# Moving the residual store ahead of the shared-expert phase, taking the shared-expert sum from PSUM on ScalarE, and accumulating it into the output by DMA

A Trainium2 kernel in raw Bass, reviewed for correctness before it was run.

## The reference

~~~python
import numpy as np
import jax
import jax.numpy as jnp
def _softmax(x, axis=-1):
    return jax.nn.softmax(x, axis=axis)
def _gelu(x):
    return jax.nn.gelu(x, approximate=True)
def _silu(x):
    return jax.nn.silu(x)
def _sigmoid(x):
    return jax.nn.sigmoid(x)
def _layernorm(x, axis=-1, eps=1e-05):
    m = jnp.mean(x, axis=axis, keepdims=True)
    v = jnp.var(x, axis=axis, keepdims=True)
    return (x - m) / jnp.sqrt(v + eps)
def _scatter_add(tgt, idx, src, axis=0):
    return tgt.at[idx].add(src)
def _segment_sum(src, seg, n):
    return jax.ops.segment_sum(src, seg, n)
kernel_name = 'mk_xattn_ffn_d1_seqx_r4_575066'
def setup_inputs(seed: int=0):
    np.random.seed(seed)
    _w = jnp.asarray
    def _rec_inputs():
        import jax
        import jax.numpy as jnp
        _rk = jax.random.key(seed)
        x = 7.22e-05 + 1 * jax.random.normal(jax.random.fold_in(_rk, 1), (4, 1024, 256), jnp.float32)
        _lenS = 1024 - jax.random.randint(jax.random.fold_in(_rk, 7), (4,), 0, max(1, 1024 // 4) + 1, jnp.int32)
        _lenS2 = 64 - jax.random.randint(jax.random.fold_in(_rk, 8), (4,), 0, max(1, 64 // 4) + 1, jnp.int32)
        _ctx_768P = jax.random.normal(jax.random.fold_in(_rk, 11), (4, 16, 192), jnp.float32)
        _ctx_768c = jax.random.dirichlet(jax.random.fold_in(_rk, 511), 0.3 * jnp.ones((16,), jnp.float32), (4, 64))
        _ctx_768t = jnp.einsum('bsk,bkd->bsd', _ctx_768c, _ctx_768P)
        _ctx_768t = _ctx_768t * jax.lax.rsqrt(jnp.mean(jnp.square(_ctx_768t)) + 1e-12) * 0.953939
        ctx_768 = -0.000191848 + 0.999787 * (_ctx_768t + 0.3 * jax.random.normal(jax.random.fold_in(_rk, 611), (4, 64, 192), jnp.float32))
        return (x, ctx_768)
    x, ctx_768 = _rec_inputs()
    def _L0_xattn_setup():
        import jax, jax.numpy as jnp
        import numpy as np
        NUM_HEADS = 16
        CLAMP = 10000.0
        key = jax.random.key(seed)
        ks = jax.random.split(key, 8)
        B, Nq, Nkv, Cq, Ckv = (4, 512, 512, 256, 192)
        s_q = 1.0 / np.sqrt(Cq)
        s_kv = 1.0 / np.sqrt(Ckv)
        return {'query': jax.random.normal(ks[0], (B, Nq, Cq), jnp.float32), 'key_value': jax.random.normal(ks[1], (B, Nkv, Ckv), jnp.float32), 'Wq': jax.random.normal(ks[2], (Cq, Cq), jnp.float32) * s_q, 'bq': jnp.zeros((Cq,), jnp.float32), 'Wk': jax.random.normal(ks[3], (Ckv, Cq), jnp.float32) * s_kv, 'bk': jnp.zeros((Cq,), jnp.float32), 'Wv': jax.random.normal(ks[4], (Ckv, Cq), jnp.float32) * s_kv, 'bv': jnp.zeros((Cq,), jnp.float32), 'Wo': jax.random.normal(ks[5], (Cq, Cq), jnp.float32) * s_q, 'bo': jnp.zeros((Cq,), jnp.float32)}
    _L0_xattn_all = _L0_xattn_setup()
    _L0_xattn_in = {k: v for k, v in _L0_xattn_all.items() if k in ('Wq', 'bq', 'Wk', 'bk', 'Wv', 'bv', 'Wo', 'bo')}
    del _L0_xattn_all
    def _L0_ffn_setup():
        import jax, jax.numpy as jnp
        import numpy as np
        E = 8
        TOP_K = 2
        SCALE = 1.0
        def _swiglu(x, wg, wu, wd):
            gate = jax.nn.silu(x @ wg.T)
            up = x @ wu.T
            return gate * up @ wd.T
        key = jax.random.key(seed)
        ks = jax.random.split(key, 8)
        B, L, D, H = (2, 512, 256, 512)
        s = 0.02
        return {'x': jax.random.normal(ks[0], (B, L, D), jnp.float32), 'gate_w': jax.random.normal(ks[1], (E, D), jnp.float32) * s, 'sh_gate': jax.random.normal(ks[2], (H, D), jnp.float32) * s, 'sh_up': jax.random.normal(ks[3], (H, D), jnp.float32) * s, 'sh_down': jax.random.normal(ks[4], (D, H), jnp.float32) * s, 'eg': jax.random.normal(ks[5], (E, H, D), jnp.float32) * s, 'eu': jax.random.normal(ks[6], (E, H, D), jnp.float32) * s, 'ed': jax.random.normal(ks[7], (E, D, H), jnp.float32) * s}
    _L0_ffn_all = _L0_ffn_setup()
    _L0_ffn_in = {k: v for k, v in _L0_ffn_all.items() if k in ('gate_w', 'sh_gate', 'sh_up', 'sh_down', 'eg', 'eu', 'ed')}
    del _L0_ffn_all
    return {'x': x, 'ctx_768': ctx_768, 'L0_xattn_Wq': _L0_xattn_in['Wq'], 'L0_xattn_bq': _L0_xattn_in['bq'], 'L0_xattn_Wk': _L0_xattn_in['Wk'], 'L0_xattn_bk': _L0_xattn_in['bk'], 'L0_xattn_Wv': _L0_xattn_in['Wv'], 'L0_xattn_bv': _L0_xattn_in['bv'], 'L0_xattn_Wo': _L0_xattn_in['Wo'], 'L0_xattn_bo': _L0_xattn_in['bo'], 'L0_ffn_gate_w': _L0_ffn_in['gate_w'], 'L0_ffn_sh_gate': _L0_ffn_in['sh_gate'], 'L0_ffn_sh_up': _L0_ffn_in['sh_up'], 'L0_ffn_sh_down': _L0_ffn_in['sh_down'], 'L0_ffn_eg': _L0_ffn_in['eg'], 'L0_ffn_eu': _L0_ffn_in['eu'], 'L0_ffn_ed': _L0_ffn_in['ed']}
def reference(x, ctx_768, L0_xattn_Wq, L0_xattn_bq, L0_xattn_Wk, L0_xattn_bk, L0_xattn_Wv, L0_xattn_bv, L0_xattn_Wo, L0_xattn_bo, L0_ffn_gate_w, L0_ffn_sh_gate, L0_ffn_sh_up, L0_ffn_sh_down, L0_ffn_eg, L0_ffn_eu, L0_ffn_ed):
    import jax
    import jax.numpy as jnp
    def _L0_xattn_ref(query, key_value, Wq, bq, Wk, bk, Wv, bv, Wo, bo):
        import jax, jax.numpy as jnp
        import numpy as np
        NUM_HEADS = 16
        CLAMP = 10000.0
        B, Nq, Cq = query.shape
        Nkv = key_value.shape[1]
        H = NUM_HEADS
        D = Cq // H
        scale = D ** (-0.5)
        q = (query @ Wq + bq).reshape(B, Nq, H, D).transpose(0, 2, 1, 3)
        k = (key_value @ Wk + bk).reshape(B, Nkv, H, D).transpose(0, 2, 1, 3)
        v = (key_value @ Wv + bv).reshape(B, Nkv, H, D).transpose(0, 2, 1, 3)
        attn = jnp.einsum('bhqd,bhkd->bhqk', q, k) * scale
        attn = jnp.clip(attn, -CLAMP, CLAMP)
        attn = jax.nn.softmax(attn, axis=-1)
        attn = jnp.where(jnp.any(jnp.isnan(attn)), jnp.asarray(1.0 / Nkv, attn.dtype), attn)
        x = jnp.einsum('bhqk,bhkd->bqhd', attn, v).reshape(B, Nq, Cq)
        return x @ Wo + bo
    def _L0_ffn_ref(x, gate_w, sh_gate, sh_up, sh_down, eg, eu, ed):
        import jax, jax.numpy as jnp
        import numpy as np
        E = 8
        TOP_K = 2
        SCALE = 1.0
        def _swiglu(x, wg, wu, wd):
            gate = jax.nn.silu(x @ wg.T)
            up = x @ wu.T
            return gate * up @ wd.T
        B, L, D = x.shape
        T = B * L
        xf = x.reshape(T, D)
        shared = _swiglu(xf, sh_gate, sh_up, sh_down)
        router_logits = xf @ gate_w.T
        router_probs = jax.nn.softmax(router_logits.astype(jnp.float32), axis=-1)
        w, idx = jax.lax.top_k(router_probs, TOP_K)
        w = w / jnp.sum(w, axis=-1, keepdims=True)
        w = w.astype(x.dtype)
        comb = jnp.zeros((T, E), dtype=x.dtype).at[jnp.arange(T)[:, None], idx].add(w)
        g = jax.nn.silu(jnp.einsum('td,ehd->teh', xf, eg))
        u = jnp.einsum('td,ehd->teh', xf, eu)
        eo = jnp.einsum('teh,edh->ted', g * u, ed)
        routed = jnp.einsum('ted,te->td', eo, comb)
        out = shared + SCALE * routed
        return out.reshape(B, L, D)
    x = x + _L0_xattn_ref(_layernorm(x, axis=-1), ctx_768, L0_xattn_Wq, L0_xattn_bq, L0_xattn_Wk, L0_xattn_bk, L0_xattn_Wv, L0_xattn_bv, L0_xattn_Wo, L0_xattn_bo)
    x = x + _L0_ffn_ref(_layernorm(x, axis=-1), L0_ffn_gate_w, L0_ffn_sh_gate, L0_ffn_sh_up, L0_ffn_sh_down, L0_ffn_eg, L0_ffn_eu, L0_ffn_ed)
    return x
_drawn_inputs = setup_inputs
def setup_inputs(seed=0):
    import zlib
    import numpy as np
    out = dict(_drawn_inputs(seed))
    spreads = {'L0_xattn_bq': (0.0, 0.34),
     'L0_xattn_bk': (0.0, 0.8),
     'L0_xattn_bv': (0.0, 0.1),
     'L0_xattn_bo': (0.0, 0.1)}
    factors = {'L0_ffn_gate_w': 4.356,
     'L0_ffn_sh_gate': 2.757,
     'L0_ffn_sh_up': 2.734,
     'L0_ffn_sh_down': 2.733,
     'L0_ffn_eg': 3.819,
     'L0_ffn_eu': 3.755,
     'L0_ffn_ed': 3.764}
    for name, (base, spread) in spreads.items():
        noise = np.random.default_rng([zlib.crc32(name.encode()), seed]).standard_normal(out[name].shape)
        drawn = base * np.exp(spread * noise) if base else spread * noise
        out[name] = jnp.asarray(drawn.astype(out[name].dtype))
    for name, factor in factors.items():
        out[name] = (out[name] * factor).astype(out[name].dtype)
    return out
~~~

## The kernel before

This version passed the check below.

Parts that the change does not touch are left out, as marked.

~~~python
from contextlib import ExitStack
import concourse.bass as bass
from concourse import mybir
ALU = mybir.AluOpType
ACT = mybir.ActivationFunctionType
AX = mybir.AxisListType
F32 = mybir.dt.float32
F16 = mybir.dt.float16
I32 = mybir.dt.int32
P = 128
RSQRT_LINKS = 12
MAGIC = 1597463007.0
def build(nc, x, ctx_t, wq, bq, wk, bk, wv, bv, wo, bo, gate_t, w_all, out):
    B, N, C = x.shape
    CK, BK = ctx_t.shape
    KV = BK // B
    E = w_all.shape[0] // 3 - 1
    HD = 16
    D = C // HD
    HF = C // P
    HH = HD // HF
    F = w_all.shape[2] // HF
    FC = F // P
    T = B * N
    NT = T // P
    GT = 4
    GC = GT * P
    NG = NT // GT
    UT = 2
    UC = UT * P
    NU = NT // UT
    UB = NU // B
    JP = 4
    CLIP = 10000.0 * D ** 0.5
    SCALE = D ** -0.5
    EPS = 1e-5
    TOP = 2
    NBIG = (TOP * T - E * (2 * P - 1) + 2 * P - 1) // (2 * P)
    NS = TOP * NT + E - 1
    NSM = NS - 2 * NBIG
    NSL = NBIG + NSM
    NGB = 6
    PICKS = TOP * NT
    PC = 16
    assert NT == 2 * PC and PC * P <= 2048
    FS = FC * NG
    FSX = FC * NGB
    RW = C + E
    RT = 4
    XB = 4
    NBUF = 6
    PB = 3
    FB = 6
    OW = 2 * D + 2
    RP = P // RT
    x_tiles = x.rearrange("b n c -> (b n) c").rearrange("(t p) c -> p t c", p=P)
    out_tiles = out[0:T, :].rearrange("(t p) c -> p t c", p=P)
    with ExitStack() as ctx:
        def sb(name, shape, dt):
            return ctx.enter_context(nc.sbuf_tensor(name, shape, dt))
        def sem(name):
            return ctx.enter_context(nc.semaphore(name))
        bank = [ctx.enter_context(nc.psum_tensor(f"bank{i}", [P, 512], F32)) for i in range(8)]
        x_sb = sb("x_sb", [P, NT, C], F32)
        qx = sb("qx", [P, 2, HF, T], F16)
        w_sh = sb("w_sh", [P, 3, 2, 1024], F16)
# ... lines 67 to 90 left out
        h_sp = stage_w[:, NBUF * C:NBUF * C + 3 * F].bitcast(F16).rearrange("p (r s n) -> p r s n", r=3, s=2)
        ht = stage_w[:, 3072:4096].bitcast(F16).rearrange("p (r s f t) -> p r s f t", r=2, s=2, f=FC)
        rows_d = nc.dram_tensor("rows_d", (T, RW), F32, kind="Internal").ap()
        ident = sb("ident", [P, P], F16)
# ... lines 95 to 166 left out
        p_l = carve([PB, 4, 512], F16)
        r_sum = carve([UT, HD], F32)
        o_f = carve([2, UT, C], F32)
        o_t = carve([2, UT, 2, HF, P], F16)
        used[0] = loads_from
        o_hl = carve([2, UT, 2, C], F16)
        assert used[0] <= loads_to
        x2 = carve([2, GT, C], F32)
# ... lines 175 to 264 left out
        st_clipped = sem("st_clipped")
        st_ready = sem("st_ready")
        exp_ready = sem("exp_ready")
        ph_ready = sem("ph_ready")
        pl_ready = sem("pl_ready")
        pv_ready = sem("pv_ready")
        norm_link = sem("norm_link")
        of_ready = sem("of_ready")
        oh_ready = sem("oh_ready")
        ol_ready = sem("ol_ready")
        ot_got = [sem("ot_got0"), sem("ot_got1")]
        y_ready = sem("y_ready")
        y_added = sem("y_added")
        rstd_ready = sem("rstd_ready")
        x2_ready = sem("x2_ready")
        x2h_ready = sem("x2h_ready")
        x2l_ready = sem("x2l_ready")
        x2t_got = [sem(f"x2t_got{i}") for i in range(XB)]
        lg_ready = sem("lg_ready")
        lg_copied = sem("lg_copied")
        route_link = sem("route_link")
        route_exp = sem("route_exp")
        route_in = sem("route_in")
        w_hi = sem("w_hi")
        w_lo = [sem(f"w_lo{i}") for i in range(4)]
        gu_ready = sem("gu_ready")
        silu_ready = sem("silu_ready")
        hf_ready = sem("hf_ready")
        hh_ready = sem("hh_ready")
        hl_ready = sem("hl_ready")
        down_used = sem("down_used")
        ffn_added = sem("ffn_added")
        out_stored = sem("out_stored")
        x2_stored = [sem(f"x2_stored{i}") for i in range(XB)]
        pick_ready = sem("pick_ready")
        count_ready = sem("count_ready")
        place_ready = sem("place_ready")
        hot_ready = sem("hot_ready")
        map_filled = sem("map_filled")
        x2p_ready = sem("x2p_ready")
        x2c_ready = sem("x2c_ready")
        x_got = [sem(f"x_got{i}") for i in range(NBUF)]
        y_out = [sem(f"y_out{i}") for i in range(NBUF)]
        xt_got = [sem(f"xt_got{i}") for i in range(NBUF)]
        sp_up = sem("sp_up")
        sp_silu = sem("sp_silu")
        sp_h = sem("sp_h")
        sp_hh = sem("sp_hh")
        sp_hl = sem("sp_hl")
        sp_used = sem("sp_used")
        sp_ht_copied = sem("sp_ht_copied")
        sp_down = sem("sp_down")
        sp_y = sem("sp_y")
        sp_w = sem("sp_w")
        sp_w_mul = sem("sp_w_mul")
        wt_ready = sem("wt_ready")
        wt_stored = sem("wt_stored")
        block = ctx.enter_context(nc.Block())
        N_CONST = 28
        N_K, N_Q, N_V = 5, 3, 9
        CHAIN_OF = (1, 2, 2, 2, 3, 3, 3, 3)
        SCORED = (0, 0, 8, 18, 29, 40, 48, 56)
        MAX_BANK = (6, 6, 6, 6, 6, 6, 7, 6)
        def run_units(body, drain):
            for u in range(NU + drain):
                body(u)
        big = [(n + 1) * NBIG // NSL > n * NBIG // NSL for n in range(NSL)]
        rank_of = [sum(big[:n]) if big[n] else n - sum(big[:n]) for n in range(NSL)]
        steps = [(n, st) for n in range(NSL) for st in range(2 if big[n] else 1)]
        NK = len(steps)
# ... lines 335 to 345 left out
        def same_kind(n, back):
            return next(o for o in range(NSL) if big[o] == big[n] and rank_of[o] == rank_of[n] - back)
        def is_big(k):
            return big[steps[k][0]]
        GATE_STEP = (4, 4, 5, 6, 7, 8, 9, 10)
        LN2_STEP = {1: 3, 2: 4, 4: 5, 5: 6, 6: 7}
        LN2_FIRST = 5
        SPLITS_IN = (0, 0, 0, 1, 0, 0, 0, 1, 1, 1, 1, 1, 1, 1, 1, 1, 1, 1, 1, 1, 1, 1, 1, 0, 0, 0, 0,
                     1, 1, 1, 2, 2)
        N_EARLY, LATE_STEP = 17, 27
        W_ORDER = (7, 8, 9, 10, 11, 12, 4, 0, 1, 2, 3, 5, 6, 13, 14, 15, 16, 17, 18, 19, 20, 21, 22, 23)
# ... lines 357 to 379 left out
        def _(sp):
            def load_x(g):
                sp.dma_start(x_sb[:, g * GT:(g + 1) * GT, :],
                             x_tiles[:, g * GT:(g + 1) * GT, :]).then_inc(x_loaded[g], 16)
            sp.dma_start(ctx_a, ctx_t[0:P, :]).then_inc(k_loaded, 16)
# ... lines 385 to 412 left out
            for v in range(NU):
                sp.wait_ge(ol_ready, v + 1)
                if v >= 2:
                    sp.wait_ge(y_ready, v - 1)
                for t in range(UT):
                    sp.dma_start_transpose(o_t[:, v % 2, t].rearrange("p s h q -> p (s h) q"),
                                           o_hl[:, v % 2, t].rearrange("p s c -> p (s c)")
# ... lines 420 to 434 left out
            for g in range(2, NG):
                transpose_x2(g)
                store_x2(g)
                if g >= 5 and g < NG - 1:
                    load_w(g + 2)
            for q in range(9, 3 * (E + 1)):
# ... lines 441 to 454 left out
        def _(pool):
# ... lines 456 to 505 left out
            def add_bo(n):
                xg = x_sb[:, bass.ts(n, GT), :]
                pool.tensor_tensor(xg, xg, bo_bc.unsqueeze(1).to_broadcast([P, GT, C]),
                                   ALU.add).then_inc(bo_added, 1)
# ... lines 510 to 545 left out
            def unit(u):
                if u == 1:
                    low_weight(1)
                for r in range(RT):
                    if r == 3 and known(u, 2):
                        v = u - 2
                        pool.wait_ge(oh_ready, v + 1)
                        if v >= 2:
                            pool.wait_ge(ot_got[v % 2], 16 * UT * (v // 2))
                        pool.tensor_tensor(o_hl[:, v % 2, :, 1], o_f[:, v % 2], o_hl[:, v % 2, :, 0],
                                           ALU.subtract).then_inc(ol_ready, 1)
                    if known(u, 0):
                        k = RT * u + r
                        pool.wait_ge(ph_ready, k + 1)
                        if u >= PB:
                            pool.wait_ge(pv_ready, u - PB + 1)
                        pool.tensor_tensor(p_l[:, u % PB, r], p_f[:, k % FB], p_h[:, u % PB, r],
                                           ALU.subtract).then_inc(pl_ready, 1)
            run_units(unit, 2)
            def gather(n):
                for r, i in zip(buffers(n), columns(n)):
                    if rank_of[n] >= 2:
                        pool.wait_ge(xt_got[r], 16 * uses(n))
                        pool.wait_ge(sp_w, same_kind(n, 2) + 1)
                    pool.indirect_dma_start(
                        out=gathered(r), out_offset=None, in_=rows_d,
                        in_offset=bass.IndirectOffsetOnAxis(ap=map_i[:, 0, i:i + 1], axis=0)).then_inc(x_got[r], 16)
            def scatter(n):
                pool.wait_ge(sp_y, n + 1)
                if n == 0:
                    pool.wait_ge(out_stored, 16 * (NG + 1))
                else:
                    for r in buffers(n - 1):
                        pool.wait_ge(y_out[r], 16 * (uses(n - 1) + 1))
                for r, i in zip(buffers(n), columns(n)):
                    pool.indirect_dma_start(
                        out=out, out_offset=bass.IndirectOffsetOnAxis(ap=map_i[:, 1, i:i + 1], axis=0),
                        in_=y_sb[:, r], in_offset=None, compute_op=ALU.add).then_inc(y_out[r], 16)
            def store_out(g):
                pool.wait_ge(ffn_added, g + 1)
                pool.dma_start(out_tiles[:, g * GT:(g + 1) * GT, :],
                               x_sb[:, g * GT:(g + 1) * GT, :]).then_inc(out_stored, 16)
            AHEAD = 3
            stored = 0
            for q in range(3, 3 * (E + 1), 2):
                if q == N_EARLY + 4:
                    pool.dma_start(out[T:T + P, :], x_sb[:, 0, :]).then_inc(out_stored, 16)
                    pool.wait_ge(place_ready, 1)
                    pool.wait_ge(wt_stored, 16)
                    for r in range(XB):
                        pool.wait_ge(x2_stored[r], 16 * (NG // XB))
                    pool.wait_ge(gu_ready, FSX)
                    for n in range(AHEAD):
                        gather(n)
                low_weight(q)
                while FC * stored + 7 <= step_of_split(q - 3):
                    store_out(stored)
                    stored += 1
            for g in range(stored, NG):
                store_out(g)
            for n in range(NSL):
                if n + AHEAD < NSL:
                    gather(n + AHEAD)
                if n >= 2:
                    scatter(n - 2)
            for n in range(NSL - 2, NSL):
                scatter(n)
        @block.scalar
        def _(act):
            def project_inputs():
                for hf in range(HF):
                    act.wait_ge(k_ready, hf + 1)
                    act.activation(k_f[:, hf], bank[hf][:, 0:BK], ACT.Identity, bias=bk_c[:, hf:hf + 1],
                                   accum_out=q_sum[:, NG * HF + hf:NG * HF + hf + 1]).then_inc(k_copied, 1)
                act.wait_ge(q_loaded, 16 * N_Q)
                act.copy(wq_hl[:, 0], wq_f).then_inc(wq_hi, 1)
                act.wait_ge(bo_ready, 1)
                act.copy(bo_bc, bank[7][:, 0:C]).then_inc(bo_copied, 1)
                act.wait_ge(const_ready, N_CONST)
            def normal(n):
# ... lines 626 to 628 left out
                for i in range(GT):
                    t = GT * n + i
                    ins = act.activation(xn[:, n % 2, i], x_sb[:, t, :], ACT.Identity,
                                         scale=rstd2[:, t:t + 1], bias=shift2[:, t:t + 1])
                ins.then_inc(xn_ready, 1)
                act.wait_ge(xn_ready, n + 1)
                if n >= 2:
                    act.wait_ge(xt_ready, n - 1)
                act.copy(xn_h[:, n % 2], xn[:, n % 2]).then_inc(xnh_ready, 1)
            def copy_xt(n):
                act.wait_ge(xt_ready, n + 1)
                if n >= 2:
                    act.wait_ge(q_ready, HF * (n - 1))
                for a in range(2):
                    act.copy(xn_t[:, n % 2, :, :, bass.ts(a, 2 * P)].rearrange("p s h (i t) -> p i s h t", i=2),
                             bank[a][:, :].bitcast(F16).rearrange("p (i s h t) -> p i s h t", i=2, s=2, h=HF)
                             ).then_inc(xt_copied, 1)
            def query(n):
# ... lines 647 to 652 left out
                for hf in range(HF):
                    act.wait_ge(qf_ready, HF * n + hf + 1)
                    act.copy(qx[:, 0, hf, bass.ts(n, GC)], q_f[:, n % 2, hf]).then_inc(qh_ready, 1)
            def copy_v(b):
                act.wait_ge(v_ready, b + 1)
                act.copy(v_f[:, b], bank[7][:, 0:C]).then_inc(v_copied, 1)
            normal(0)
            project_inputs()
# ... lines 661 to 671 left out
            def split_hi(q):
                w = weight_of(q)
                act.wait_ge(w_loaded[q % 4], 16 * (q // 4 + 1))
                act.copy(w[:, 0], w_stage[:, q % 4, :]).then_inc(w_hi, 1)
            def exps(u, r):
                k = RT * u + r
# ... lines 678 to 681 left out
            def cast_p(u, r):
                k = RT * u + r
                act.wait_ge(exp_ready, k + 1)
                if u >= PB:
                    act.wait_ge(pv_ready, u - PB + 1)
                act.copy(p_h[:, u % PB, r], p_f[:, k % FB]).then_inc(ph_ready, 1)
            def copy_x2(g):
                act.wait_ge(x2p_ready, g + 1)
                for a in range(2):
                    act.copy(qx[:, :, :, g * GC + a * 2 * P:g * GC + (a + 1) * 2 * P].rearrange(
                        "p s h (i t) -> p i s h t", i=2),
                             bank[g + (a if g == 0 else 2 * a)][:, :].bitcast(F16).rearrange(
                                 "p (i s h t) -> p i s h t", i=2, s=2, h=HF)).then_inc(x2c_ready, 1)
            def norm2(g):
# ... lines 696 to 698 left out
                for i in range(GT):
                    t = GT * g + i
                    ins = act.activation(x2[:, g % 2, i], x_sb[:, t, :], ACT.Identity,
                                         scale=rstd2[:, t:t + 1], bias=shift2[:, t:t + 1])
                ins.then_inc(x2_ready, 1)
# ... lines 704 to 706 left out
                if g >= XB:
# ... lines 708 to 711 left out
                    act.wait_ge(x2_stored[g % XB], 16)
                act.copy(x2_hl[g % XB][:, :, 0], x2[:, g % 2]).then_inc(x2h_ready, 1)
            def unit(u):
                if known(u, 0):
# ... lines 716 to 721 left out
                if known(u, 2):
                    v = u - 2
                    act.wait_ge(of_ready, v + 1)
                    if v >= 2:
                        act.wait_ge(ot_got[v % 2], 16 * UT * (v // 2))
                    act.copy(o_hl[:, v % 2, :, 0], o_f[:, v % 2]).then_inc(oh_ready, 1)
                if known(u, 0):
                    cast_p(u, RT - 1)
# ... lines 730 to 732 left out
                if u == NU - 1:
                    norm2(0)
                if u == NU:
                    norm2(1)
            def shared_step(k):
                hc = k % FC
                act.wait_ge(gu_ready, k + 1)
                if k >= 3:
                    act.wait_ge(hf_ready, k - 2)
                act.activation(g_f[:, k % 3], bank[hc % 2][:, :], ACT.Silu).then_inc(silu_ready, 1)
                if k == 0:
                    copy_x2(1)
                if k in LN2_STEP:
                    norm2(LN2_STEP[k])
                if k == 15:
                    act.wait_ge(route_in, 1)
                    act.activation(w2[:, :], w2[:, :], ACT.Exp).then_inc(route_exp, 1)
                if k == LATE_STEP:
                    act.wait_ge(place_ready, 1)
                    act.wait_ge(wt_stored, 16)
                for w in splits_of(k):
                    if w == 6:
                        act.wait_ge(y_ready, NU)
                    if w == 8:
                        act.wait_ge(x2l_ready, NG)
                        for r in range(XB):
                            act.wait_ge(x2t_got[r], 16 * GT * x2_by_dma(r))
                            act.wait_ge(x2_stored[r], 16 * (NG // XB))
                    split_hi(w + 3)
                act.wait_ge(hf_ready, k + 1)
                if k >= 3:
                    act.wait_ge(down_used, k - 2)
                act.copy(h_h[:, k % 3], bank[2 + hc % 2][:, :]).then_inc(hh_ready, 1)
            run_units(unit, 2)
            norm2(2)
            act.wait_ge(pl_ready, RT * NU)
            for k in range(FS):
                shared_step(k)
            weights_split(act)
            def slot_step(k):
                if k < NK:
                    act.wait_ge(sp_up, k + 1)
                    if k >= 2:
                        act.wait_ge(sp_h, k - 1)
                    act.activation(act_g[:, k % 2], bank[k % 2][:, :], ACT.Silu).then_inc(sp_silu, 1)
                if k >= 1 and not is_big(k - 1):
                    m = rank_of[steps[k - 1][0]]
                    act.wait_ge(sp_used, k)
                    if m >= 2:
                        act.wait_ge(sp_down, m - 1)
                    act.copy(ht[:, m % 2], bank[4][:, :].bitcast(F16).rearrange(
                        "p (s f t) -> p s f t", s=2, f=FC)).then_inc(sp_ht_copied, 1)
                if k < NK:
                    act.wait_ge(sp_h, k + 1)
                    if k >= 3:
                        act.wait_ge(sp_used, k - 2)
                    act.copy(h_sp[:, k % 3, 0], h_f[:, k % 2]).then_inc(sp_hh, 1)
            for k in range(NK + 1):
                slot_step(k)
        @block.vector
        def _(dve):
            links = [0]
            def link(ins):
                links[0] += 1
                ins.then_inc(dve_link, 1)
                dve.wait_ge(dve_link, links[0])
            def moments1(g):
                dve.wait_ge(x_loaded[g], 16)
                for i in range(GT):
                    ins = dve.bn_stats(stats1[:, GT * g + i], x_sb[:, GT * g + i, :])
                link(ins)
                for i in range(GT):
# ... lines 805 to 877 left out
            def normalise(v):
                dve.wait_ge(pv_ready, v + 1)
                for t in range(UT):
                    ins = dve.reciprocal(r_sum[:, t].rearrange("p (j h) -> p j h", h=2),
                                         bank[4 + t][:, 0:HD // 2 * OW].rearrange(
# ... lines 883 to 885 left out
                if v >= 2:
                    dve.wait_ge(ol_ready, v - 1)
                for t in range(UT):
                    ins = dve.tensor_tensor(
                        o_f[:, v % 2, t].rearrange("p (j h d) -> p j h d", j=HD // 2, h=2),
# ... lines 891 to 901 left out
            def residual(v):
                dve.wait_ge(y_ready, v + 1)
                if v == 0:
                    dve.wait_ge(bo_added, NG)
                xu = x_sb[:, bass.ts(v, UT), :]
                dve.tensor_tensor(xu, xu, bank[6][:, :].rearrange("p (t c) -> p t c", t=UT),
                                  ALU.add).then_inc(y_added, 1)
            def moments(v):
                dve.wait_ge(y_added, v + 1)
                for t in range(UT):
                    link2(dve.bn_stats(stats[:, v % 2, t], x_sb[:, UT * v + t, :]), False)
            def mean_and_variance(v):
                dve.wait_ge(ln2_link, seen2[0])
                for t in range(UT):
                    link2(dve.bn_aggr(mv2[:, UT * v + t], stats[:, v % 2, t]), False)
            def split_lo(q):
                if q % 2 == 0:
# ... lines 919 to 1087 left out
                dve.wait_ge(map_filled, PICKS // PC)
                halves, upper, extra, token = map_f[:, 0:2], map_f[:, 2], map_f[:, 3], map_f[:, 4]
                link3(dve.tensor_reduce(halves, bank[6][:, 0:4 * NS].rearrange("p (k h n) -> p h n k", k=TOP, h=2),
                                        AX.X, ALU.add))
                link3(dve.tensor_scalar(upper, halves[:, 1], 0.5, float(PC * P), ALU.is_gt, ALU.mult))
                link3(dve.tensor_tensor(token, halves[:, 0], halves[:, 1], ALU.add))
                link3(dve.tensor_tensor(token, token, upper, ALU.add))
                link3(dve.tensor_scalar(extra, token, 0.5, dump_row[:, 0:1], ALU.is_lt, ALU.mult))
                link3(dve.scalar_tensor_tensor(out=map_i[:, 1], in0=token, scalar=-1.0, in1=extra,
                                               op0=ALU.add, op1=ALU.add))
                dve.tensor_scalar(map_i[:, 0], token, -1.0, 0.0, ALU.add, ALU.max).then_inc(place_ready, 1)
            def hidden_low(k):
                dve.wait_ge(hh_ready, k + 1)
                if k >= 3:
                    dve.wait_ge(down_used, k - 2)
                dve.tensor_tensor(h_l[:, k % 3], bank[2 + k % FC % 2][:, :], h_h[:, k % 3],
                                  ALU.subtract).then_inc(hl_ready, 1)
            def shared_step(k):
                n, hc = divmod(k, FC)
                dve.wait_ge(silu_ready, k + 1)
                dve.tensor_tensor(bank[2 + hc % 2][:, :], bank[2 + hc % 2][:, :], g_f[:, k % 3],
                                  ALU.mult).then_inc(hf_ready, 1)
                if k >= 1:
                    hidden_low(k - 1)
                if k == 1:
                    rows_of(NU - 1)
                if k == 2:
                    scale_guess2(slice(LN2_FIRST * GT, NT))
                if k == 3:
                    scale_and_shift2(slice(LN2_FIRST * GT, NT))
                for g in range(NG):
                    if k == GATE_STEP[g] + 1:
                        take_logits(g)
                if hc == 1 and n > 0:
                    add_shared(n - 1)
                if k - 1 in LN2_STEP:
                    low_half(LN2_STEP[k - 1])
                if k == 11:
                    best_first()
                if k == 12:
                    best_second()
                if k == 13:
                    two_picked()
                if k == 15:
                    weights()
                if k == 16:
                    runs_of_experts()
                if k == 17:
                    kinds_of_slots()
                if k == 18:
                    places_in_experts()
                if k == 19:
                    places()
                if k == 20:
                    for r in range(XB):
                        dve.wait_ge(x2t_got[r], 16 * GT * x2_by_dma(r))
                        dve.wait_ge(x2_stored[r], 16 * (NG // XB))
                if 20 <= k < 24:
                    one_hot(k - 20)
                if k == 24:
                    experts_of_slots()
                if k == 26:
                    read_map()
                for w in splits_of(k):
                    split_lo(w + 3)
            def add_shared(n):
                dve.wait_ge(down_used, FC * (n + 1))
                for i in range(GT // 2):
                    xt = x_sb[:, GT * n + 2 * i:GT * n + 2 * i + 2, :]
                    ins = dve.tensor_tensor(xt, xt, bank[4 + i][:, :].rearrange("p (t c) -> p t c", t=2), ALU.add)
                ins.then_inc(ffn_added, 1)
            run_units(unit, 4)
            for k in range(FS):
                shared_step(k)
            hidden_low(FS - 1)
            add_shared(NG - 1)
            def lane_weights(n):
                at = rank_of[n] if big[n] else NBIG + rank_of[n]
                r = buffers(n)
                for a in r:
                    dve.wait_ge(x_got[a], 16 * (uses(n) + 1))
                held = (xg_big[:, r[0]:r[0] + 2] if big[n] else xg_small[:, r[0] - 4:r[0] - 3])[:, :, C:RW]
                dve.tensor_tensor(pick_w[:, r[0]:r[-1] + 1], held,
                                  slot_1h[:, at:at + 1, :].to_broadcast([P, len(r), E]), ALU.mult).then_inc(sp_w_mul, 1)
                dve.wait_ge(sp_w_mul, n + 1)
                dve.tensor_reduce(lane_w[:, r[0]:r[-1] + 1], pick_w[:, r[0]:r[-1] + 1], AX.X,
                                  ALU.add).then_inc(sp_w, 1)
            def slot_step(k):
                if k < NK:
                    dve.wait_ge(sp_silu, k + 1)
                    if k >= 2:
                        dve.wait_ge(sp_hh, k - 1)
                    dve.tensor_tensor(h_f[:, k % 2], bank[2 + k % 2][:, :], act_g[:, k % 2],
                                      ALU.mult).then_inc(sp_h, 1)
                if k >= 2 and last_step[steps[k - 2][0]] == k - 2:
                    n = steps[k - 2][0]
                    r = buffers(n)
                    if big[n]:
                        dve.wait_ge(sp_used, k - 1)
                    else:
                        dve.wait_ge(sp_down, rank_of[n] + 1)
                    if rank_of[n] >= 2:
                        for a in r:
                            dve.wait_ge(y_out[a], 16 * uses(n))
                    dve.wait_ge(sp_w, n + 1)
                    for t, a in enumerate(r):
                        ins = dve.tensor_scalar(y_sb[:, a], bank[5 + n % 3][:, bass.ts(t, C)],
                                                lane_w[:, a:a + 1], None, ALU.mult)
                    ins.then_inc(sp_y, 1)
                if k < NK:
                    dve.wait_ge(sp_hh, k + 1)
                    dve.tensor_tensor(h_sp[:, k % 3, 1], h_f[:, k % 2], h_sp[:, k % 3, 0],
                                      ALU.subtract).then_inc(sp_hl, 1)
                if k < NK and steps[k][1] == 0:
                    lane_weights(steps[k][0])
            for k in range(NK + 2):
                slot_step(k)
        @block.tensor
        def _(pe):
# ... lines 1207 to 1225 left out
            THREE = ((0, 0), (0, 1), (1, 0))
            def row_scores(js):
                for j in js:
                    t, hf = divmod(j, HF)
                    n, i = divmod(t, GT)
                    if i == 0 and hf == 0:
                        pe.wait_ge(kblk_ready, HF * (n * B // NG + 1))
                    pe.wait_ge(qh_ready, HF * n + hf + 1)
# ... lines 1234 to 1265 left out
            def query(n):
# ... lines 1267 to 1269 left out
                for hf in range(HF):
                    if n > 0:
                        pe.wait_ge(qf_ready, HF * (n - 1) + hf + 1)
                    for i, (a, c) in enumerate(THREE):
                        for cc in range(HF):
                            ins = mm(bank[2 + hf][:, :], wq_hl[:, a, cc, bass.ts(hf, P)], xn_t[:, n % 2, c, cc],
                                     i == 0 and cc == 0, i == 2 and cc == HF - 1)
                            if (i, cc) == (2, HF - 1):
                                ins.then_inc(q_ready, 1)
# ... lines 1279 to 1294 left out
            def scores(u):
# ... lines 1296 to 1299 left out
                for hf in range(HF):
                    for i, (a, c) in enumerate(THREE):
                        for r in range(RT):
                            rows = slice(r * RP, (r + 1) * RP)
                            ins = mm(bank[r][:, bass.ts(hf, UC)],
                                     k_blk[rows, a, u // UB, hf, 2 * r:2 * r + 2, :].rearrange("p h k -> p (h k)"),
                                     qx[rows, c, hf, bass.ts(u, UC)], hf == 0 and i == 0, False)
                            if hf == HF - 1 and i == 2:
                                ins.then_inc(st_scored, 1)
            def subtract_max(u, r):
# ... lines 1310 to 1316 left out
            def weigh(u, r):
                if r == 0 and u == 0:
                    pe.wait_ge(smax_used, HF * NT)
                    pe.wait_ge(vblk_ready, 4)
                if r == 0 and u > 0:
                    pe.wait_ge(of_ready, u)
                par, b = u % PB, u // UB
                pe.wait_ge(pl_ready, RT * u + r + 1)
                for hf in range(HF):
                    j = RT * hf + r
                    for t in range(UT):
                        c = slice(hf * UC + t * P, hf * UC + t * P + P)
                        o = bank[4 + t][:, j * OW:j * OW + OW]
# ... lines 1330 to 1345 left out
            def project(u):
                pe.wait_ge(ot_got[u % 2], 16 * UT * (u // 2 + 1))
                if u == 0:
                    pe.wait_ge(proj_split, 2)
                    pe.wait_ge(mt_copied, NG)
                if u >= 1:
                    pe.wait_ge(y_added, u)
                for t in range(UT):
                    for i, (a, c) in enumerate(THREE):
                        for hf in range(HF):
                            ins = mm(bank[6][:, bass.ts(t, C)], o_t[:, u % 2, t, c, hf],
                                     wo_hl[:, a, hf], t == 0 and i == 0 and hf == 0, i == 2 and hf == HF - 1)
                ins.then_inc(y_ready, 1)
            def x2_transposed(g):
# ... lines 1360 to 1363 left out
            def gate(g):
                x2_transposed(g)
                if g < 2:
                    pe.wait_ge(y_added, NU)
                    pe.wait_ge(rstd_ready, 2)
                else:
                    pe.wait_ge(lg_copied, g - 1)
                for t in range(GT):
                    for c in range(2):
                        for hf in range(HF):
                            ins = mm(bank[6 + g % 2][:, bass.ts(t, 2 * E)], qx[:, c, hf, bass.ts(GT * g + t, P)],
                                     gate_hl[:, hf].rearrange("p s e -> p (s e)"), t == 0 and c == 0 and hf == 0,
                                     c == 1 and hf == HF - 1)
                ins.then_inc(lg_ready, 1)
            def unit(u):
# ... lines 1379 to 1402 left out
            def fill_map(c):
# ... lines 1404 to 1406 left out
                for j in range(PC):
                    ins = mm(bank[6][:, c * NS:(c + 1) * NS], hot_lane[:, c % 2, j], hot_tile[:, c % 2, j],
                             c == 0 and j == 0, c == PICKS // PC - 1 and j == PC - 1)
                ins.then_inc(map_filled, 1)
            def up(k):
                n, hc = divmod(k, FC)
                if hc == 0:
                    x2_transposed(n)
                if k == 1:
# ... lines 1416 to 1418 left out
                for m in range(2):
                    if m == 1 and k >= 2:
                        pe.wait_ge(hl_ready, k - 1)
                    for i, (a, c) in enumerate(THREE):
                        for hf in range(HF):
                            ins = mm(bank[2 * m + hc % 2][:, :],
                                     w_sh[:, m, a, hf * F + hc * P:hf * F + hc * P + P],
                                     qx[:, c, hf, bass.ts(n, GC)],
                                     i == 0 and hf == 0, i == 2 and hf == HF - 1)
                ins.then_inc(gu_ready, 1)
            def down(k):
                n, hc = divmod(k, FC)
                pe.wait_ge(hl_ready, k + 1)
                if k == 0:
                    pe.wait_ge(of_ready, NU)
                    pe.wait_ge(w_lo[2], 1)
                if hc == 0 and n > 0:
                    pe.wait_ge(ffn_added, n)
                for t in range(GT):
                    o = bank[4 + t // 2][:, bass.ts(t % 2, C)]
                    for i, (a, c) in enumerate(THREE):
                        ins = mm(o, (h_h, h_l)[c][:, k % 3, bass.ts(t, P)], w_sh[:, 2, a, bass.ts(hc, C)],
                                 hc == 0 and i == 0 and t % 2 == 0, hc == FC - 1 and i == 2)
                ins.then_inc(down_used, 1)
            for r in range(2):
                pe.wait_ge(w_lo[r], 1)
# ... lines 1445 to 1465 left out
            def up_big(k, e):
                n, st = steps[k]
                r = buffers(n)[0]
                for m in range(2):
                    for f in range(2):
                        for i, (a, c) in enumerate(THREE):
                            for hf in range(HF):
                                ins = mm(bank[2 * m + k % 2][:, bass.ts(f, 2 * P)],
                                         w_rt[:, bass.ds(e, 1), m, a,
                                              hf * F + (2 * st + f) * P:hf * F + (2 * st + f + 1) * P].squeeze(1),
                                         xgt[:, r:r + 2, c * HF + hf], f == 0 and i == 0 and hf == 0,
                                         i == 2 and hf == HF - 1)
                ins.then_inc(sp_up, 1)
# ... lines 1479 to 1521 left out
            def slot_step(k):
# ... lines 1523 to 1530 left out
                if k == 2:
                    pe.wait_ge(ffn_added, NG)
                if k >= 2:
                    n, st = steps[k - 2]
# ... lines 1535 to 1541 left out
def kernel(**inputs):
# ... lines 1543 to 1563 left out
    aps = [nc.dram_tensor(f"in_{k}", v.shape, mb.dt.from_np(v.dtype), kind="ExternalInput").ap()
# ... lines 1565 to 1567 left out
    out = nc.dram_tensor("out_0", (n_rows + spare, n_cols), mb.dt.float32, kind="ExternalOutput").ap()
# ... lines 1569 to 1572 left out
~~~

## The change

The change relieves VectorE of the shared-expert addition. GpSimd first stores the post-attention residual `x_sb` to `out`. Once a group's residual is stored, ScalarE copies that group's shared-expert result from PSUM banks 4 and 5 over its `x_sb` tiles. GpSimd then adds those tiles into `out` with an accumulating DMA, and the routed-expert scatters follow as before.

~~~diff
--- before.py
+++ after.py
@@ -294,8 +294,9 @@
         hl_ready = sem("hl_ready")
         down_used = sem("down_used")
         ffn_added = sem("ffn_added")
         out_stored = sem("out_stored")
+        x_stored = sem("x_stored")
         x2_stored = [sem(f"x2_stored{i}") for i in range(XB)]
         pick_ready = sem("pick_ready")
         count_ready = sem("count_ready")
         place_ready = sem("place_ready")
@@ -582,10 +583,16 @@
                         out=out, out_offset=bass.IndirectOffsetOnAxis(ap=map_i[:, 1, i:i + 1], axis=0),
                         in_=y_sb[:, r], in_offset=None, compute_op=ALU.add).then_inc(y_out[r], 16)
             def store_out(g):
                 pool.wait_ge(ffn_added, g + 1)
+                pool.dma_start(out_tiles[:, g * GT:(g + 1) * GT, :], x_sb[:, g * GT:(g + 1) * GT, :],
+                               accum_op=ALU.add).then_inc(out_stored, 16)
+            def store_x(g):
+                pool.wait_ge(y_added, GT // UT * (g + 1))
                 pool.dma_start(out_tiles[:, g * GT:(g + 1) * GT, :],
-                               x_sb[:, g * GT:(g + 1) * GT, :]).then_inc(out_stored, 16)
+                               x_sb[:, g * GT:(g + 1) * GT, :]).then_inc(x_stored, 16)
+            for g in range(NG):
+                store_x(g)
             AHEAD = 3
             stored = 0
             for q in range(3, 3 * (E + 1), 2):
                 if q == N_EARLY + 4:
@@ -762,13 +769,23 @@
                 act.wait_ge(hf_ready, k + 1)
                 if k >= 3:
                     act.wait_ge(down_used, k - 2)
                 act.copy(h_h[:, k % 3], bank[2 + hc % 2][:, :]).then_inc(hh_ready, 1)
+                if hc == 1 and k > FC:
+                    take_shared(k // FC - 1)
+            def take_shared(n):
+                act.wait_ge(down_used, FC * (n + 1))
+                act.wait_ge(x_stored, 16 * (n + 1))
+                for i in range(GT // 2):
+                    ins = act.copy(x_sb[:, GT * n + 2 * i:GT * n + 2 * i + 2, :],
+                                   bank[4 + i][:, :].rearrange("p (t c) -> p t c", t=2))
+                ins.then_inc(ffn_added, 1)
             run_units(unit, 2)
             norm2(2)
             act.wait_ge(pl_ready, RT * NU)
             for k in range(FS):
                 shared_step(k)
+            take_shared(NG - 1)
             weights_split(act)
             def slot_step(k):
                 if k < NK:
                     act.wait_ge(sp_up, k + 1)
@@ -1117,10 +1134,8 @@
                     scale_and_shift2(slice(LN2_FIRST * GT, NT))
                 for g in range(NG):
                     if k == GATE_STEP[g] + 1:
                         take_logits(g)
-                if hc == 1 and n > 0:
-                    add_shared(n - 1)
                 if k - 1 in LN2_STEP:
                     low_half(LN2_STEP[k - 1])
                 if k == 11:
                     best_first()
@@ -1149,19 +1164,12 @@
                 if k == 26:
                     read_map()
                 for w in splits_of(k):
                     split_lo(w + 3)
-            def add_shared(n):
-                dve.wait_ge(down_used, FC * (n + 1))
-                for i in range(GT // 2):
-                    xt = x_sb[:, GT * n + 2 * i:GT * n + 2 * i + 2, :]
-                    ins = dve.tensor_tensor(xt, xt, bank[4 + i][:, :].rearrange("p (t c) -> p t c", t=2), ALU.add)
-                ins.then_inc(ffn_added, 1)
             run_units(unit, 4)
             for k in range(FS):
                 shared_step(k)
             hidden_low(FS - 1)
-            add_shared(NG - 1)
             def lane_weights(n):
                 at = rank_of[n] if big[n] else NBIG + rank_of[n]
                 r = buffers(n)
                 for a in r:
~~~

## The check

The check is the build for the chip, then a run in the instruction-level simulator with its race detector on. The run must end, and the outputs must be finite and agree with the reference within bounds. The ways it can end:

A. it passes
B. a data race: two accesses to the same memory (SBUF, PSUM or DRAM) that nothing orders, a PSUM bank conflict among them
C. a semaphore race: a wait that different increments can meet, or an increment or clear that is not ordered with a wait and can change what the wait sees
D. deadlock or hang: instructions wait on each other for ever, whether the build finds the cycle, the simulator stops, or the run times out
E. NaN or inf turns up in an output or on the way
F. wrong values: finite, but they differ from the reference by more than the check allows
G. a read of memory that was never written or still holds another tile's data, or an access out of bounds
H. the build refuses the kernel: no space, an operand or instruction that the hardware rules do not allow, or a check of the builder such as low-precision accumulation
I. the chip stops the program with an error

## The review, before the run

Sizes: T = 4096, NT = 32, GT = 4, NG = 8, UT = 2, NU = 16, FC = 4, FS = 32.

**`x_stored`, the new semaphore.** This place deserves the least trust. Pool runs `for g in range(NG): store_x(g)`. Each call waits only for `y_added >= 2*(g+1)`, then issues a DMA that adds 16 to the same `x_stored`. Nothing makes store g+1 wait for store g.

Pool arrives there after `run_units(unit, 2)`, when most residuals are already added, so several stores go out back to back. ScalarE then waits for partial counts: `act.wait_ge(x_stored, 16 * (n + 1))`, so 16, 32, up to 128. For n = 0, a count of 16 can come from store 0, from any other store, or from a mixture of engine completions.

The Trainium skill's page "DMA: Bandwidth & Descriptors" warns of this case. Two DMAs in flight on one semaphore let a partial wait pass before the earlier one has landed, and sharing a queue does not order completions. Only n = 7, which waits for all 128, is sound.

Two things rest on these waits:
- ScalarE overwrites the `x_sb` tiles that the store may still be reading.
- `store_out(g)` does a read-modify-write of the `out` rows that `store_x(g)` may still be writing. Its only order is `ffn_added`, which comes from the same wait.

The rest of the kernel avoids this shape. It uses `x_loaded[g]`, `x2_stored[g % XB]`, `x_got[r]`, `y_out[r]` and `ot_got[v % 2]`, or it waits for a full total. `out_stored` is shared, but its visible wait is for the full `16 * (NG + 1)`.

**`out_stored` totals.** Eight accumulating stores plus the dump-row store give 9 × 16 = 144. `scatter(0)` waits for 144. Safe.

**`ffn_added`.** In the loop `hc == 1 and k > FC` gives k = 5, 9, …, 29, so n = 0…6. The call after the loop gives n = 7. That is eight increments in order from ScalarE alone, the only writer after the change. PE `down` waits for n before reusing banks 4 and 5, and slot step 2 waits for NG. Safe.

**Banks 4 and 5.** `take_shared` waits `down_used >= FC*(n+1)`, so PE has finished that group. VectorE no longer reads these banks in this phase. No collision is visible.

**Other readers of `x_sb`.** `norm2(g)` reads it on ScalarE, at the latest in step 6 for g = 7. The overwrite of group 7 comes after step 31, and group 0, overwritten at step 5, was normalised at `u == NU - 1`. VectorE's `bn_stats` reads feed the `rstd2` that `norm2` uses. The dump-row store reads `x_sb[:, 0, :]` after Pool has passed `ffn_added >= 1` for `store_out(0)`, so it is finite and settled.

**Deadlock.** Pool now waits for `y_added` 16 before `low_weight(3)`. That split needs `split_hi(3)` from ScalarE step 3, while residual 15 lies in VectorE's shared step 1 and needs no expert weight.

ScalarE at step k = 4n+5 waits for `down(k-2)`, as VectorE did before, and only after giving `hh_ready` for k. `down(k-2)` needs `hl_ready` k-1, from an earlier VectorE step. For n up to 6, `store_out(n)` follows a split at step at least 4n+7, later than `take_shared(n)`; `store_out(7)` comes after Pool's loop of splits. No cycle found.

**Shapes and rules.** The `[P, 2, 256]` copy matches on both sides. Accumulation from GpSimd is allowed for DMA. `take_shared` is defined before `shared_step` is called. The plain store initialises `out` before the add.

**Numerics.** It is the same fp32 sum with the final add moved to the DMA. Safe if ordered.

The main uncertainty is whether the detector treats stores on one Pool queue as ordered. The author's split semaphores elsewhere suggest it does not.

Chances: A 0.14, B 0.09, C 0.69, D 0.02, E 0.005, F 0.015, G 0.005, H 0.025, I 0.01.

Forecast: C

## The result

The version failed with a semaphore race.

~~~text
SemaphoreRace: Activation (I-2267) waits for semaphore $190 x_stored >= 16, which can be met by Pool (I-818) (incremented it to 16) and also by Pool (I-832) (incremented it to 128): on hardware the wait may pass after either.
~~~

## The repair

A later version passed the same check. Against the failing version:

~~~diff
--- before.py
+++ after.py
@@ -289,19 +289,19 @@
         w_lo = [sem(f"w_lo{i}") for i in range(4)]
         gu_ready = sem("gu_ready")
         silu_ready = sem("silu_ready")
         hf_ready = sem("hf_ready")
         hh_ready = sem("hh_ready")
         hl_ready = sem("hl_ready")
         down_used = sem("down_used")
         ffn_added = sem("ffn_added")
         out_stored = sem("out_stored")
-        x_stored = sem("x_stored")
+        x_stored = [sem(f"x_stored{g}") for g in range(NG)]
         x2_stored = [sem(f"x2_stored{i}") for i in range(XB)]
         pick_ready = sem("pick_ready")
         count_ready = sem("count_ready")
         place_ready = sem("place_ready")
         hot_ready = sem("hot_ready")
         map_filled = sem("map_filled")
         x2p_ready = sem("x2p_ready")
         x2c_ready = sem("x2c_ready")
         x_got = [sem(f"x_got{i}") for i in range(NBUF)]
@@ -583,19 +583,19 @@
                         out=out, out_offset=bass.IndirectOffsetOnAxis(ap=map_i[:, 1, i:i + 1], axis=0),
                         in_=y_sb[:, r], in_offset=None, compute_op=ALU.add).then_inc(y_out[r], 16)
             def store_out(g):
                 pool.wait_ge(ffn_added, g + 1)
                 pool.dma_start(out_tiles[:, g * GT:(g + 1) * GT, :], x_sb[:, g * GT:(g + 1) * GT, :],
                                accum_op=ALU.add).then_inc(out_stored, 16)
             def store_x(g):
                 pool.wait_ge(y_added, GT // UT * (g + 1))
                 pool.dma_start(out_tiles[:, g * GT:(g + 1) * GT, :],
-                               x_sb[:, g * GT:(g + 1) * GT, :]).then_inc(x_stored, 16)
+                               x_sb[:, g * GT:(g + 1) * GT, :]).then_inc(x_stored[g], 16)
             for g in range(NG):
                 store_x(g)
             AHEAD = 3
             stored = 0
             for q in range(3, 3 * (E + 1), 2):
                 if q == N_EARLY + 4:
                     pool.dma_start(out[T:T + P, :], x_sb[:, 0, :]).then_inc(out_stored, 16)
                     pool.wait_ge(place_ready, 1)
                     pool.wait_ge(wt_stored, 16)
@@ -768,19 +768,19 @@
                     split_hi(w + 3)
                 act.wait_ge(hf_ready, k + 1)
                 if k >= 3:
                     act.wait_ge(down_used, k - 2)
                 act.copy(h_h[:, k % 3], bank[2 + hc % 2][:, :]).then_inc(hh_ready, 1)
                 if hc == 1 and k > FC:
                     take_shared(k // FC - 1)
             def take_shared(n):
                 act.wait_ge(down_used, FC * (n + 1))
-                act.wait_ge(x_stored, 16 * (n + 1))
+                act.wait_ge(x_stored[n], 16)
                 for i in range(GT // 2):
                     ins = act.copy(x_sb[:, GT * n + 2 * i:GT * n + 2 * i + 2, :],
                                    bank[4 + i][:, :].rearrange("p (t c) -> p t c", t=2))
                 ins.then_inc(ffn_added, 1)
             run_units(unit, 2)
             norm2(2)
             act.wait_ge(pl_ready, RT * NU)
             for k in range(FS):
                 shared_step(k)
~~~

## Why

**The fault.** Eight DMAs count on one semaphore, and the waiter asks for a partial count.

- Pool runs `for g in range(NG): store_x(g)`, with NG = 8. Each call ends in `.then_inc(x_stored, 16)`, so the total is 8 × 16 = 128.
- Between two stores Pool waits only for `y_added`, at `GT // UT * (g + 1)` = 2, 4, …, 16. Those waits follow the residual additions. None of them waits for the previous store to finish, so several stores can be in flight together.
- ScalarE waits in `take_shared(n)` with `act.wait_ge(x_stored, 16 * (n + 1))`.

**The message.** The wait it names is `x_stored >= 16`, so 16 * (n + 1) = 16 and n = 0. That is `take_shared(0)`, called in shared step k = 5, the first with `hc == 1 and k > FC`.

The first increment brings the semaphore to 16 and the eighth brings it to 128. The instruction numbers fit this. I-818 and I-832 are 14 apart, which is seven trips of two Pool instructions, one wait and one DMA. On that count I-818 is the store of g = 0 and I-832 the store of g = 7.

ScalarE intends the increment of g = 0. Nothing in the code holds the later increments back until that wait has passed. Nothing makes store 0 land before them either. The checker therefore finds that the wait may pass after either.

By the same arithmetic the waits for 32 to 112 do not name a store. Only the wait for 128, at n = 7, needs all eight. The message shows only the first wait, so it does not say whether the others would also have been reported.

**What hung on the wait.**

- `act.copy(x_sb[:, GT * n + 2 * i:…` overwrites the tiles that `store_x(n)` reads.
- `ffn_added`, raised after those copies, is what `store_out(n)` waits for before it adds into the `out` rows that `store_x(n)` writes.

If the wait passes on another store's increments, neither order holds.

**The repair.** It changes three places, and all three belong to the cure:

- `x_stored = [sem(f"x_stored{g}") for g in range(NG)]` gives each group its own semaphore.
- `.then_inc(x_stored[g], 16)` makes store g the only incrementer of its semaphore, once.
- `act.wait_ge(x_stored[n], 16)` now has one way to be met: the full completion of store n.

This cures the order and does not merely silence the check. The overwrite of group n follows the complete store of group n. Through `ffn_added` the accumulating DMA follows it too. The ScalarE copy, the accumulating DMA, the removal of `add_shared` from VectorE and the shared `out_stored` stand unchanged in the version that passed, so none of them was the fault.

Keeping one semaphore and waiting for `16 * NG` in every `take_shared` would also name all the stores, at the price of holding group 0 until group 7 is stored. That is not run.

**Not settled.** The run stopped at the semaphore race. It does not show whether any value would have come out wrong, nor whether the checker would have reported a data race on `x_sb` or `out` as well.

## On a chip

It can do harm: the Trainium skill's page "DMA: Bandwidth & Descriptors" says that a wait can pass early when two DMAs in flight share a semaphore, and reports stale data seen on trn2 from this. Here ScalarE could then overwrite residual tiles still being read, and the accumulating store could meet the plain store on the same `out` rows. How often the timing would allow it is not shown.

## The review in hindsight

The review was right, in cause and in letter. The deciding step was to set `.then_inc(x_stored, 16)` in an eight-trip loop beside `act.wait_ge(x_stored, 16 * (n + 1))` and to ask which store a count of 16 belongs to: "Nothing makes store g+1 wait for store g." It then traced what depends on that wait, the `x_sb` overwrite and, through `ffn_added`, the accumulate into `out`.

It also separated this semaphore from `out_stored`, also shared by several DMAs but waited for at its full total of 144. The repaired version keeps `out_stored` as it was and passes, which bears that out.

Its stated doubt was whether the checker treats stores on one Pool queue as ordered. The message settles that for these completion increments: it names two Pool increments of the same semaphore as able to meet the wait.

## What to carry to other kernels

When a change adds a loop of DMAs that all increment one semaphore, look at every wait on it. A wait for the full total is met only when all have landed, but a wait for a smaller 16 * (n + 1) does not say that DMA n has landed when nothing holds the later DMAs back until that wait has passed or the first n + 1 DMAs have landed. Issue order on one queue is no substitute; in that case give each transfer that can be in flight its own semaphore, or wait for the full total. Then follow the weak wait to everything that leans on it, such as an overwrite of the source or an accumulate into the destination.
